# A change to a kernel

A Trainium2 kernel in raw Bass. Each change is traced through the code before it is run; then its result is given, and at the end why.

## The inputs

From the reference program:

~~~python
kernel_name = 'mk_flamingo_gated_d1_seqx_r4_ab3ac4'
~~~

The reference program's inputs, by name, type and shape:

~~~text
x: float32 [4, 512, 512]
ctx_2048: float32 [4, 512, 512]
g_xattn: float32 [1]
g_ffn: float32 [1]
L0_ffn_Wg: float32 [512, 8]
L0_ffn_w1: float32 [8, 512, 2048]
L0_ffn_w2: float32 [8, 2048, 512]
~~~

## The kernel

This version passes the check below. Parts that the changes do not touch are left out, as marked.

~~~python
from contextlib import ExitStack
import concourse.bass as bass
from concourse import mybir
F32 = mybir.dt.float32
F16 = mybir.dt.float16
BF16 = mybir.dt.bfloat16
I32 = mybir.dt.int32
ALU = mybir.AluOpType
ACT = mybir.ActivationFunctionType
X = mybir.AxisListType.X
P = 128
B, T, D = 4, 512, 512
E, F = 8, 2048
S = B * T
C = 640
MT = T // P
NT = S // P
KD = D // P
NF = F // P
NS = C // P
WIDE = 512
FULL = WIDE // P
REST = C - WIDE
PART = 32
# ... lines 25 to 34 left out
GROUPS = ((0, 8), (8, 12), (12, 16))
W1_TILES = (0, 1, 3, 7)
NORMS = ((0, 4), (4, 8), (8, 12), (12, 15), (15, 16))
# ... lines 38 to 40 left out
W_LEAST = 2.0 ** -100
NORM_LEAST = 2.0 ** -60
GATE_SCALE = 2.0 ** 14
# ... lines 44 to 49 stand in the diff
def alone(eng, sem):
    eng.sem_inc(sem, 1)
class Chain:
    def __init__(self, eng, sem, base, steps):
        self.eng, self.sem, self.base, self.steps, self.n = eng, sem, base, steps, 0
    def step(self, ins):
        ins.then_inc(self.sem, 1)
        self.n += 1
        self.eng.wait_ge(self.sem, self.base + self.n)
    def end(self):
        assert self.n == self.steps, (self.n, self.steps)
def build(nc, x, ctx_in, g_xattn, g_ffn, wg, w1, w2, out, xsplit, lists):
    with ExitStack() as stack:
        def sb(name, shape, dt):
            return stack.enter_context(nc.sbuf_tensor(name, shape, dt))
# ... lines 65 to 73 left out
        w1_t = w1.rearrange("e (k p) f -> e p k f", p=P)
# ... lines 75 to 78 left out
        w1_stage = sb("w1_stage", [P, KD, F], F32)
        w2_stage = sb("w2_stage", [P, NF, D], F32)
        w1_split = sb("w1_split", [P, 2, KD, F], F16)
        KB = 256
        region = sb("region", [P, 102 * KB], F32)
        def cut(start_kib, kib, dt=F32):
            piece = region[:, start_kib * KB:(start_kib + kib) * KB]
            return piece if dt == F32 else piece.bitcast(dt)
        w2_split = cut(0, 32, F16).rearrange("p (h f d) -> p h f d", h=2, f=NF)
        hidden = cut(32, 32, F16).rearrange("p (h f c) -> p h f c", h=2, f=NF)
        hidden_rest = cut(64, 8, F16).rearrange("p (h f r c) -> p h f r c", h=2, r=PARTS, f=NF)
        rest_rows = cut(64, 8, F16).rearrange("p (h n) -> p h n", h=2)[:, :, 0:NF * PART]
        xT = cut(72, 10, F16).rearrange("p (j c) -> p j c", j=2 * KD)
        x_slots = cut(82, 10, F16).rearrange("p (s c) -> p s c", s=NS)
# ... lines 93 to 104 left out
        c_most_diag = small[0:JC, 2 * P:2 * P + JC]
        c_most = small[0:JC, 2 * P + JC:2 * P + JC + 1]
        c_deq, c_up, x_deq, x_up = (
# ... lines 108 to 113 stand in the diff
            return piece if dt == F32 else piece.bitcast(dt)
        xqT = [room(8, 8), xqT_odd]
# ... lines 116 to 119 left out
        ident16 = sb("ident16", [P, P], F16)
        before = sb("before", [P, P], F16)
# ... lines 122 to 124 left out
        slot_iota = sb("slot_iota", [P, C], F16)
# ... lines 126 to 142 left out
        std2_b = sb("std2_b", [P, NT], F32)
        rstd_b = sb("rstd_b", [P, NT], F32)
# ... lines 145 to 150 stand in the diff
        marks = sb("marks", [P, NT, 1], F16)
        notes = sb("notes", [P, 2, NT, 2], F32)
# ... lines 153 to 158 left out
        slot_now = sb("slot_now", [P, NT], F32)
        found = sb("found", [P, NS, 3], F32)
        empty = sb("empty", [P, NS], F32)
        row_next = sb("row_next", [P, NS], I32)
        back_next = sb("back_next", [P, NS], I32)
        back_now = sb("back_now", [P, NS], I32)
        unscale_now = sb("unscale_now", [P, 2], F32)
# ... lines 166 to 171 stand in the diff
        spare = sb("spare", [P, 2], F32)
        peak_all = sb("peak_all", [P, 2], F32)
# ... lines 174 to 178 left out
        mm1 = [ps(f"mm1_{i}", [P, 2, 512], F32) for i in range(2)]
        mm2 = [ps(f"mm2_{i}", [P, D], F32) for i in range(2)]
        marks_ps = ps("marks_ps", [P, 512], F32)
        xT_ps = ps("xT_ps", [P, 2 * KD, P], F16)
        def products(f):
            return mm1[0][:, f % 2, :]
# ... lines 185 to 191 left out
        prod = [mm2[0][:, :], mm2[1][:, :]]
        rest_columns = cut(64, 8, F16).rearrange("p (h n) -> p h n", h=2)
        w2_rows = cut(0, 32, F16).rearrange("p (h n) -> p h n", h=2)
        def rest_piece(h, c):
# ... lines 196 to 201 stand in the diff
            return [i0 <= i < i1 for i0, i1 in NORMS].index(True)
        def logits_of(g):
# ... lines 204 to 206 left out
        xT_banks = [xT_ps, mm2[0][:, :].bitcast(F16).rearrange("p (j t) -> p j t", j=2 * KD)]
# ... lines 208 to 211 left out
        place_ps = mm1[0][:, 0, 0:(NT + 1) * E].rearrange("p (i e) -> p i e", i=NT + 1)
# ... lines 213 to 216 left out
        def first_onehot(i):
            if i < FIRST_KEPT:
                return cut(32, 8, F16)[:, i * C:(i + 1) * C]
            return cut(48, 16, F16)[:, (i - FIRST_KEPT) * C:(i - FIRST_KEPT + 1) * C]
        found_ps = marks_ps[:, 0:NS * 3].rearrange("p (s c) -> p s c", s=NS)
        names = """consts_in gains_in w1_in0 w1_in1 w1_in2 w1_in3 w2_in0 w2_in1
        w2_in2 w2_in3 rows_out split_out const_base ident_ready consts tanh_ready prep
        var1 std1_ready centred x_up_ready x_mag_ready x_rounded xT_turned xqT_ready
        ctop ctop_turned ctop_diag ctop_all c_kept c_up_ready c_mag_ready c_rounded
        grammed squared summed sums_read prod_done prod_read mean2 row_squared std2_ready norm_scale xn_ready xn_hi
# ... lines 227 to 233 stand in the diff
        ctx_in_sem = [sem(f"ctx_in{b}") for b in range(B)]
        w1_in = [q[f"w1_in{k}"] for k in range(KD)]
        w2_in = [q[f"w2_in{k}"] for k in range(KD)]
        x_upped = [sem(f"x_upped{b}") for b in range(B)]
        xq_ready = [sem(f"xq_ready{b}") for b in range(B)]
        c_upped = [sem(f"c_upped{b}") for b in range(B)]
        c_ready = [sem(f"c_ready{b}") for b in range(B)]
        split_ready = [sem(f"split_ready{b}") for b in range(B)]
        x_got = [sem(f"x_got{s}") for s in range(NS)]
        acc_got = [sem(f"acc_got{s}") for s in range(NS)]
        xT_in = [sem(f"xT_in{s}") for s in range(NS)]
        rows_back = [sem(f"rows_back{s}") for s in range(NS)]
# ... lines 246 to 249 left out
        def _(sp):
            for b in range(B):
                sp.dma_start(x_all[:, b * MT:(b + 1) * MT, :], x_t[:, b * MT:(b + 1) * MT, :]).then_inc(x_in[b], 16)
                sp.dma_start(ctx[b].rearrange("p (k n) -> p k n", k=KD), ctx_t[b]).then_inc(ctx_in_sem[b], 16)
            def first_w1():
                for k in range(KD):
                    sp.dma_start(w1_stage[:, k, :], w1_t[0, :, k, :]).then_inc(w1_in[k], 16)
            def first_w2():
                for k in range(KD):
                    sp.dma_start(w2_stage[:, WF * k:WF * (k + 1), :],
                                 w2_t[0, :, WF * k:WF * (k + 1), :]).then_inc(w2_in[k], 16)
            def store_split(b, h):
# ... lines 262 to 278 stand in the diff
                for s in range(NS):
                    if s == FULL:
                        sp.wait_ge(q["rest_first"], n)
                        alone(sp, q["sp_passed"])
                        sp.wait_ge(q["rest_more"], n * (PARTS - 1))
                        alone(sp, q["sp_passed"])
                    sp.wait_ge(x_got[s], 16 * n + 16)
                    alone(sp, q["sp_passed"])
                    sp.dma_start_transpose(xT[:, :, s * P:(s + 1) * P], x_slots[:, s, :]).then_inc(xT_in[s], 16)
            def load_w1_part(e, k, after):
                sp.wait_ge(q["w1_lo"], after * KD + k + 1)
                if W1_TILES[k] > 0:
                    alone(sp, q["sp_passed"])
                    sp.wait_ge(q["mm1_done"], after * NF + W1_TILES[k])
                alone(sp, q["sp_passed"])
                sp.dma_start(w1_stage[:, k, :], w1_t[e, :, k, :]).then_inc(w1_in[k], 16)
            def load_w2_part(e, k, after):
                sp.wait_ge(q["w2_lo"], after * NF + WF * (k + 1))
# ... lines 297 to 316 stand in the diff
        @block.gpsimd
        def _(pool):
            for t, v in ((eps4, 4.0 * EPS), (eps_row, 4.0 * D * D * EPS), (unit448, 1.0 / FP8_MAX), (ident32, 0.0), (ones32, 1.0), (ident16, 0.0),
                         (before, 0.0), (ones16, 1.0), (lower_e, 0.0), (spare, 0.0), (zeros, 0.0)):
                last = nc.gpsimd.memset(t[:], v)
            last.then_inc(q["const_base"], 1)
            pool.wait_ge(q["const_base"], 1)
            for t in (ident32, ident16):
                last = nc.gpsimd.affine_select(out=t[:, :], in_=t[:, :], compare_op=ALU.not_equal, fill=1.0, base=0,
                                               pattern=[[-1, P]], channel_multiplier=1)
                if t is ident32:
                    last.then_inc(q["ident_ready"], 1)
            nc.gpsimd.affine_select(out=before[:, :], in_=before[:, :], compare_op=ALU.is_ge, fill=1.0, base=0,
                                    pattern=[[-1, P]], channel_multiplier=1)
            nc.gpsimd.affine_select(out=lower_e[:, :, :], in_=lower_e[:, :, :], compare_op=ALU.is_ge, fill=1.0,
                                    base=0, pattern=[[-1, E], [1, E]], channel_multiplier=0)
# ... lines 333 to 378 left out
            def weight_peak(j, n):
                pool.wait_ge(q[f"peak{j + 1}_in"], n)
                alone(pool, q["pool_passed"])
                nc.gpsimd.partition_all_reduce(peak_all[:, j:j + 1], peak[:, j:j + 1], P,
                                               bass.bass_isa.ReduceOp.max).then_inc(q[f"peak{j + 1}_out"], 1)
            def gather_x(n, first=False):
                pool.wait_ge(q["idx_ready"], n + 1)
                if not first:
# ... lines 387 to 396 stand in the diff
                        acc[:, s, :], None, out_rows,
                        bass.IndirectOffsetOnAxis(ap=row_next[:, s:s + 1], axis=0)).then_inc(acc_got[s], 16)
            def scatter(e, s):
                pool.wait_ge(q["combined"], e * NS + ORDER.index(s) + 2)
                alone(pool, q["pool_passed"])
                pool.indirect_dma_start(
                    out_rows, bass.IndirectOffsetOnAxis(ap=back_now[:, s:s + 1], axis=0), acc[:, s, :], None,
                    bounds_check=S - 1, oob_is_err=False).then_inc(rows_back[s], 16)
# ... lines 405 to 415 stand in the diff
                    need(pool, q["mm1_done"], min(NF, note_after(2 * i + w)))
                    pool.indirect_dma_start(
                        lists, bass.IndirectOffsetOnAxis(ap=goals[:, w, i:i + 1], axis=0), notes[:, w, i, :], None,
                        bounds_check=E * C - 1, oob_is_err=False).then_inc(q["lists_out"], 16)
            pool.wait_ge(q["lists_out"], 16 * 2 * NT)
            pool.dma_start(entries[:, :, :], lists_t[0]).then_inc(q["entries_in"], 16)
            with nc.gpsimd.Fori(0, E - 1) as e:
                weight_peak(0, e + 1)
                pool.wait_ge(q["now_ready"], e * NOW_STEPS + 1)
# ... lines 425 to 439 left out
        def _(pe):
# ... lines 441 to 476 left out
            def router(b, ms=range(MT)):
                for m in ms:
                    i = b * MT + m
                    g = group_of(i)
                    if g == 2:
                        pe.wait_ge(q["xqT_ready"], NT)
                    else:
                        pe.wait_ge(q["c_kept"], B)
                        need(pe, q["logits_read"], min(g, 2))
                    pe.wait_ge(q["xnT_ready"], i + 1)
                    if i == 0:
                        pe.wait_ge(q["consts_in"], 16)
                    bank = mm1[0][:, 1, :] if g >= 2 else spare_ps
                    for k in range(KD):
                        mm = pe.matmul(bank[:, i * E:(i + COPIES) * E], xnT[:, m, k, :],
                                       wg_sb[:, k, :].unsqueeze(1).broadcast_to([P, COPIES, E]),
                                       start=(k == 0), stop=(k == KD - 1), skip_group_check=True)
                    mm.then_inc(q["logits_done"], 1)
            def gram(j, k):
# ... lines 496 to 499 left out
                for c in range(NF):
                    piece = tops[:, c * P:(c + 1) * P]
                    mm = pe.matmul(gram_ps, piece, piece, start=(k == 0 and c == 0), stop=(k == KD - 1 and c == NF - 1),
                                   skip_group_check=True)
                mm.then_inc(q["grammed"], 1)
            def sums(j):
                pe.wait_ge(q["squared"], j + 1)
                pe.matmul(sums_ps, ones32[:, :], squares[:, j:j + 1], start=True, stop=True,
                          skip_group_check=True).then_inc(q["summed"], 1)
            def place(g):
                pe.wait_ge(q["chosen_ready"], g + 1)
                if g == 0:
                    pe.wait_ge(q["xqT_ready"], NT)
                else:
                    pe.wait_ge(q["place_read"], g)
                for j in range(*GROUPS[g]):
                    pe.matmul(place_ps[:, j, :], before[:, :], chosen16[:, j, :], start=(j == 0), stop=False,
                              skip_group_check=True)
                    mm = pe.matmul(place_ps[:, j + 1:NT + 1, :], ones16[:, :],
# ... lines 519 to 540 stand in the diff
            spread_tops(1)
            gram(0, 0)
# ... lines 543 to 589 left out
            attend(3, [3])
            turn_norm(2, [3])
# ... lines 592 to 615 stand in the diff
                        for wh, xh in PASSES:
                            pe.matmul(rest1_flat[:, bass.ds(f * PART, PART)], w1_split[:, wh, k, bass.ds(f * P, P)],
                                      xT[:, xh * KD + k, bass.ds(c * PART + WIDE, PART)],
                                      start=(k == 0 and wh + xh == 0), stop=(k == KD - 1 and wh == 1))
# ... lines 620 to 623 left out
            def first_rows():
                wide = F // PARTS
                for k in range(KD):
                    for wh, xh in PASSES:
                        for g in range(PARTS):
                            mm = pe.matmul(rest1_flat[PART * g:PART * (g + 1), :], xT[:, xh * KD + k, WIDE:WIDE + PART],
# ... lines 630 to 632 left out
            def turn_rows():
                for hh in range(2):
                    for j in range(NF // PARTS):
                        mm = pe.transpose(rest_turns[:, hh, j, :], rest_rows[:, hh, P * j:P * (j + 1)], ident16[:, :])
# ... lines 637 to 667 left out
            def small_rest(e, last):
# ... lines 669 to 673 left out
                for j in range(NF // PARTS):
                    for hh, wh in PASSES:
                        for g in range(PARTS):
                            f = g * (NF // PARTS) + j
                            mm = pe.matmul(rest2[PART * g:PART * (g + 1), :], hidden_rest[:, hh, f, 0, :],
                                           w2_split[:, wh, f, :], start=(j == 0 and hh + wh == 0),
                                           stop=(j == NF // PARTS - 1 and hh == 1))
                mm.then_inc(q["rest2_done"], 1)
            def large_rest(e, last):
# ... lines 683 to 687 left out
                second(e, 1, last, NF // 2, NF)
                pe.wait_ge(q["rest2_read"], e + 1)
                pe.wait_ge(q["rest_lo"], e * PARTS + PARTS + 1)
                second_rest(0, True)
# ... lines 692 to 701 stand in the diff
                            if f == 0 and wh + xh == 0:
# ... lines 703 to 713 stand in the diff
                    no_rest(e, last)
                with pe.Else():
                    some_rest(e, last)
                    with pe.If(load <= WIDE + PART):
                        small_rest(e, last)
                    with pe.Else():
                        large_rest(e, last)
# ... lines 721 to 729 stand in the diff
                return x_all[:, b * MT + m, :]
            def split_w1(n, k):
                act.wait_ge(q["scale1_ready"], n + 1)
                if isinstance(n, int) and k >= 2:
                    act.wait_ge(q["prod_done"], 3 * MT)
                nc.scalar.activation(w1_split[:, 0, k, :], w1_stage[:, k, :], ACT.Copy,
                                     scale=w_scale[:, 0:1]).then_inc(q["w1_hi"], 1)
# ... lines 737 to 742 left out
            def centre(b):
                act.wait_ge(q["var1"], b + 1)
                need(act, q["xT_turned"], (b - 1) * MT)
                for m in range(MT):
                    last = nc.scalar.activation(xq[b % 2][:, m * D:(m + 1) * D], x_tile(b, m), ACT.Identity,
                                                bias=mv[:, b % 2, m, 0:1], scale=-1.0)
                last.then_inc(q["centred"], 1)
            def by_parts(b, ms, scales):
                for j in range(ms[0] * KD, (ms[-1] + 1) * KD):
                    last = nc.scalar.activation(xq[b % 2][:, j * P:(j + 1) * P], xq[b % 2][:, j * P:(j + 1) * P], ACT.Copy,
# ... lines 753 to 809 left out
            def copy_norm(b, ms):
                for m in ms:
                    need(act, q["logits_done"], (b - 1) * MT + m + 1)
                    act.wait_ge(q["xnT_turned"], b * MT + m + 1)
                    nc.scalar.activation(xnT[:, m, :, :], turn_ns[m % 2], ACT.Copy).then_inc(q["xnT_ready"], 1)
            def halve(b, h):
# ... lines 816 to 818 left out
                nc.scalar.activation(xn_split[:, half, 0, :], xn[:, half, :], ACT.Copy).then_inc(q["xn_hi"], 1)
            def keep_logits(g):
                tiles = slice(*GROUPS[g])
                act.wait_ge(q["logits_done"], GROUPS[g][1])
                nc.scalar.activation(logits[:, tiles, :], logits_of(g)[:, tiles, :], ACT.Copy).then_inc(q["logits_read"], 1)
            def exponents():
                act.wait_ge(q["exp_in"], 1)
# ... lines 826 to 833 stand in the diff
            first_root(0)
            centre(0)
# ... lines 836 to 934 left out
            copy_norm(3, [1])
            halve(3, 0)
# ... lines 937 to 955 stand in the diff
                    else:
                        act.wait_ge(q["rest_more"], e * (PARTS - 1) + c)
                    act.wait_ge(q["rest_lo"], e * PARTS + c + 1)
                    nc.scalar.activation(rest_piece(0, c), rest1, ACT.Relu).then_inc(q["rest_hi"], 1)
                    if c == 0:
                        act.wait_ge(q["rest_turned"], e + 1)
                        act.wait_ge(q["rest_lo"], e * PARTS + 2)
                        for hh in range(2):
                            ins = nc.scalar.activation(
                                hidden_rest[:, hh, :, 0, :].rearrange("p (g j) c -> p g j c", g=PARTS),
                                rest_turns[:, hh, :, :].rearrange("p j (g c) -> p g j c", g=PARTS), ACT.Copy)
                        ins.then_inc(q["rest_kept"], 1)
# ... lines 968 to 976 stand in the diff
            dve.sem_inc(q["hidden_done"], 2)
            dve.sem_inc(q["combined"], 1)
# ... lines 979 to 992 left out
            def row_stats(b):
                dve.wait_ge(x_in[b], 16)
                need(dve, q["var1"], b)
                for m in range(MT):
                    last = V.bn_stats(bn[:, m, :], x_tile(b, m))
                prep.step(last)
                need(dve, q["centred"], b - 1)
                for m in range(MT):
                    last = V.bn_aggr(mv[:, b % 2, m, :], bn[:, m, :])
# ... lines 1002 to 1071 left out
            def norm_scale(g):
                tiles = slice(*NORMS[g])
                dve.wait_ge(q["std2_ready"], g + 1)
                dve.wait_ge(q["mean2"], g + 1)
                prep.step(V.reciprocal(std2_b[:, tiles], std_b[:, tiles]))
                prep.step(V.scalar_tensor_tensor(std2_b[:, tiles], row_square[:, tiles], D * EPS, std2_b[:, tiles], ALU.add,
                                                 ALU.mult))
                prep.step(V.scalar_tensor_tensor(std2_b[:, tiles], std_b[:, tiles], 0.25 / D, std2_b[:, tiles], ALU.mult,
                                                 ALU.add))
                prep.step(V.reciprocal(rstd_b[:, tiles], std2_b[:, tiles]))
                V.tensor_tensor(shift[:, tiles], neg_mean[:, tiles], rstd_b[:, tiles], ALU.mult).then_inc(q["norm_scale"], 1)
# ... lines 1083 to 1091 left out
            def first_scale(j):
                u = unit[:, j:j + 1]
                dve.wait_ge(q["summed"], j + 1)
                V.tensor_scalar(u, sums_ps, NORM_LEAST * NORM_LEAST, None, ALU.max).then_inc(q["sums_read"], 1)
                dve.wait_ge(q["sums_read"], j + 1)
                prep.step(V.tensor_scalar(u.bitcast(I32), u.bitcast(I32), 1, None, ALU.logical_shift_right))
                prep.step(V.tensor_scalar(u.bitcast(I32), u.bitcast(I32), float(HALF_BIAS), None, ALU.add))
                prep.step(V.tensor_scalar(u.bitcast(I32), u.bitcast(I32), EXPONENT, None, ALU.bitwise_and))
                V.tensor_scalar(w_unscale[:, j:j + 1], u, 1.0 / NORM_TOP, None, ALU.mult)
                prep.step(V.reciprocal(w_scale[:, j:j + 1], u))
                V.tensor_scalar(w_scale[:, j:j + 1], w_scale[:, j:j + 1], NORM_TOP, None,
                                ALU.mult).then_inc(q[f"scale{j + 1}_ready"], 1)
                dve.wait_ge(q[f"scale{j + 1}_ready"], 1)
# ... lines 1105 to 1135 left out
            def choose(g):
                i0, i1 = GROUPS[g]
                n, tiles = i1 - i0, slice(i0, i1)
                dve.wait_ge(q["logits_read"], g + 1)
                dve.wait_ge(q["xT_turned"], (B - 1) * MT)
                if g == 0:
                    dve.wait_ge(q["consts"], 1)
                logit = logits[:, tiles, :]
                mine, other = over(logit, E), logit.unsqueeze(2).broadcast_to([P, n, E, E])
                lower = lower_e[:, :, :].unsqueeze(1).broadcast_to([P, n, E, E])
                prep.step(V.tensor_tensor(above[:, tiles], other, mine, ALU.subtract))
                prep.step(V.scalar_tensor_tensor(equal[:, tiles], above[:, tiles], 0.0, lower, ALU.is_equal, ALU.mult))
                prep.step(V.scalar_tensor_tensor(above[:, tiles], above[:, tiles], 0.0, equal[:, tiles], ALU.is_gt, ALU.add))
                prep.step(V.tensor_reduce(chosen[:, tiles, :], above[:, tiles], X, ALU.add))
                V.tensor_scalar(chosen16[:, tiles, :], chosen[:, tiles, :], 2.0, None,
                                ALU.is_lt).then_inc(q["chosen_ready"], 1)
                prep.step(V.tensor_scalar(chosen[:, tiles, :], chosen[:, tiles, :], 2.0, None, ALU.is_lt))
            def first_places(g):
                tiles = slice(*GROUPS[g])
# ... lines 1155 to 1175 stand in the diff
            def places():
                dve.wait_ge(q["place_read"], len(GROUPS))
                prep.step(V.scalar_tensor_tensor(chosen[:, :, :], place_ps[:, 0:NT, :], float(C), chosen[:, :, :],
# ... lines 1179 to 1184 stand in the diff
                V.tensor_tensor(prob[:, :, :], logits[:, :, :], over(row_a[:, :], E), ALU.subtract).then_inc(q["exp_in"], 1)
            def gates():
                dve.wait_ge(q["exp_out"], 1)
                prep.step(V.tensor_reduce(row_a[:, :], prob[:, :, :], X, ALU.add))
# ... lines 1189 to 1192 left out
            def notes_of_rows():
# ... lines 1194 to 1196 left out
                for w in range(2):
                    here = here_gates[:, w, :, :]
                    prep.step(V.tensor_tensor(here, codes[:, :, :], over(code_of[:, w, :], E), ALU.is_equal))
                    prep.step(V.tensor_tensor(here, here, prob[:, :, :], ALU.mult))
                    V.tensor_reduce(notes[:, w, :, 1], here, X, ALU.add)
# ... lines 1202 to 1210 stand in the diff
                V.tensor_scalar(empty[:, :], entries[:, :, 0], 0.0, SKIP, ALU.is_equal, ALU.mult)
                ch.step(V.tensor_scalar(row_next[:, :], entries[:, :, 0], -1.0, 0.0, ALU.add, ALU.max))
                V.scalar_tensor_tensor(back_next[:, :], entries[:, :, 0], -1.0, empty[:, :], ALU.add,
                                       ALU.add).then_inc(q["idx_ready"], 1)
# ... lines 1215 to 1287 left out
            choose(0)
            residual(3, [3])
# ... lines 1290 to 1319 stand in the diff
                                           w2_split[:, 0, f, :], ALU.mult, ALU.subtract).then_inc(q["w2_lo"], 1)
                    if not last:
                        ins = peak_w1(n, f)
                        if f == NF - 1:
                            ins.then_inc(q["peaked"], 1)
                            dve.wait_ge(q["peaked"], e * 2 + 1)
                            w_peak(n, 0)
                def combine(s):
                    dve.wait_ge(q["mm2_done"], e * FULL + s + 1)
                    V.scalar_tensor_tensor(acc[:, s, :], mm2[s % 2][:, :], gate_now[:, s:s + 1], acc[:, s, :],
                                           ALU.mult, ALU.add).then_inc(q["combined"], 1)
                def low_rest(c):
                    dve.wait_ge(q["rest_hi"], e * PARTS + c + 1)
                    V.scalar_tensor_tensor(rest_piece(1, c), rest1, 0.0, rest_piece(0, c),
                                           ALU.max, ALU.subtract).then_inc(q["rest_lo"], 1)
# ... lines 1335 to 1372 left out
                if not last:
                    peak_w2(n, 2)
                    peak_w2(n, 3).then_inc(q["peaked"], 1)
                    dve.wait_ge(q["peaked"], e * 2 + 2)
# ... lines 1377 to 1383 left out
                if not last:
                    w_scales(n, 1, e * 2 * SCALE_STEPS + SCALE_STEPS)
# ... lines 1386 to 1392 stand in the diff
def kernel(**inputs):
    import numpy as np
# ... lines 1395 to 1407 left out
~~~

## The check

Each version is built for the chip and then run in the instruction-level simulator with its race detector on. The run must end, and the outputs must be finite and agree with the reference within bounds. A version can fail by a data race, a semaphore race, a deadlock, NaN or inf, wrong values, a read of memory that it has not written, or a refusal by the build. The simulator fills memory that was never written with NaN and refuses most reads of bytes that still belong to an earlier tile.

## Change 1, to the kernel above

~~~diff
--- before.py
+++ after.py
@@ -44,6 +44,8 @@
 SKIP = 4096.0
 FREE_NOTES = 4
 COPIES = 16
+SOON = 3 * MT
+QUADS = F // WIDE
 def need(eng, sem, value):
     if not isinstance(value, int) or value > 0:
         eng.wait_ge(sem, value)
@@ -108,6 +110,9 @@
             small[:, 3 * P + j * B * JC:3 * P + (j + 1) * B * JC].rearrange("p (b j) -> p b j", b=B) for j in range(4))
         x_top = small[:, 5 * P:5 * P + JC]
         c_top = small[:, 6 * P:6 * P + JC]
+        early_xT = cut(0, 2, F16).rearrange("p (j c) -> p j c", j=2 * KD)
+        early_x = cut(2, 2, F16)
+        early_rows = cut(64, 8, F16).rearrange("p (h f) -> p h f", h=2)
         rooms = w1_split[:, :, :, :].rearrange("p h k f -> p (h k f)").bitcast(F32)
         def room(start_kib, kib, dt=F32):
             piece = rooms[:, start_kib * KB:(start_kib + kib) * KB]
@@ -145,6 +150,7 @@
         squares = sb("squares", [P, 2], F32)
         chosen16 = sb("chosen16", [P, NT, E], F16)
         loads = sb("loads", [P, E], I32)
+        lack = sb("lack", [P, 2], F32)
         row_a = sb("row_a", [P, NT], F32)
         codes = sb("codes", [P, NT, E], F32)
         first_code = sb("first_code", [P, E], F32)
@@ -166,6 +172,7 @@
         gate_now = sb("gate_now", [P, NS], F32)
         gate_rest = sb("gate_rest", [P, 2], F32)
         is_small = sb("is_small", [P, E], F32)
+        room_used = sb("room_used", [P, E], F32)
         top1 = sb("top1", [P, NF], F32)
         top2 = sb("top2", [P, KD], F32)
         peak = sb("peak", [P, 2], F32)
@@ -196,6 +203,11 @@
             if c == 0:
                 return rest_rows[:, h, :].rearrange("p (f c) -> p f c", f=NF)
             return hidden_rest[:, h, :, c, :]
+        early_banks = [mm1[1][:, 0, :], mm1[1][:, 1, :], mm2[1][:, :], mm1[1][:, 0, :]]
+        def columns_from(e):
+            return P if isinstance(e, int) and e == 0 else 0
+        def early_piece(j):
+            return j % 2, slice((j // 2) * 2 * KD, (j // 2 + 1) * 2 * KD)
         def group_of(i):
             return [i0 <= i < i1 for i0, i1 in GROUPS].index(True)
         def norm_of(i):
@@ -227,7 +239,7 @@
         xnT_turned xnT_ready logits_done logits_read exp_in exp_out chosen_ready rows_found placed place_read loads_ready listed
         notes_ready zeros_in lists_out entries_in pool_passed dve_passed pe_passed onehot_ready found_done idx_ready
         peak1_in peak1_out peak2_in peak2_out scale1_ready scale2_ready scaling
-        peaked now_ready w1_hi w1_lo w2_hi w2_lo mm1_done hidden_hi hidden_done mm2_done combined
+        peaked now_ready w1_hi w1_lo w2_hi w2_lo mm1_done hidden_hi hidden_done early_onehot early_found early_row early_done early_hi early_lo early_back early_kept split_late mm2_done combined
         turned_slots sp_passed rest_first rest_turned rest_kept rest_more rest_hi rest_lo rest2_done rest2_read rest_sum""".split()
         q = {n: sem(n) for n in names}
         x_in = [sem(f"x_in{b}") for b in range(B)]
@@ -262,17 +274,18 @@
                 sp.wait_ge(split_ready[b], h + 1)
                 half = slice(h * MT // 2, (h + 1) * MT // 2)
                 sp.dma_start(xsplit_t[b][:, half, :], xn_split[:, half, :, :].rearrange("p m h d -> p m (h d)")).then_inc(
-                    q["split_out"], 16)
+                    q["split_late" if b == B - 1 else "split_out"], 16)
             def store_rows(b):
                 sp.wait_ge(q["prod_read"], (b + 1) * MT)
                 sp.dma_start(out_t[b], x_all[:, b * MT:(b + 1) * MT, :]).then_inc(q["rows_out"], 16)
             first_w1()
             sp.wait_ge(q["prod_done"], 2 * MT)
             first_w2()
-            for b in range(B):
+            for b in range(B - 1):
                 store_split(b, 0)
                 store_split(b, 1)
                 store_rows(b)
+            store_rows(B - 1)
             def turn_slots(n):
                 sp.wait_ge(q["mm1_done"], n * NF)
                 alone(sp, q["sp_passed"])
@@ -297,20 +310,27 @@
                 alone(sp, q["sp_passed"])
                 sp.dma_start(w2_stage[:, WF * k:WF * (k + 1), :],
                              w2_t[e, :, WF * k:WF * (k + 1), :]).then_inc(w2_in[k], 16)
+            load_w1_part(1, 0, 0)
+            store_split(B - 1, 0)
+            store_split(B - 1, 1)
             sp.wait_ge(x_got[FULL - 1], 16)
             alone(sp, q["sp_passed"])
-            load_w1_part(1, 0, 0)
+            sp.wait_ge(q["w1_lo"], 2)
+            sp.dma_start(w1_stage[:, 1, :], w1_t[1, :, 1, :]).then_inc(w1_in[1], 16)
             sp.wait_ge(x_got[FULL], 16)
             sp.dma_start_transpose(xT[:, :, FULL * P:NS * P], x_slots[:, FULL, :]).then_inc(xT_in[FULL], 16)
-            def weights(e):
-                load_w1_part(e + 1, 1, e)
+            def weights(e, first=False):
+                if not first:
+                    load_w1_part(e + 1, 1, e)
                 load_w1_part(e + 1, 2, e)
                 load_w2_part(e + 1, 0, e)
                 load_w1_part(e + 1, 3, e)
                 for k in range(1, KD):
                     load_w2_part(e + 1, k, e)
                 turn_slots(e + 1)
-            with nc.sync.Fori(0, E - 2) as e:
+            weights(0, True)
+            load_w1_part(2, 0, 1)
+            with nc.sync.Fori(1, E - 2) as e:
                 weights(e)
                 load_w1_part(e + 2, 0, e + 1)
             weights(E - 2)
@@ -387,10 +407,17 @@
                     for s in range(NS):
                         pool.wait_ge(xT_in[s], 16 * n)
                 alone(pool, q["pool_passed"])
-                for s in range(NS):
+                for s in range(1 if first else 0, NS):
                     pool.indirect_dma_start(
                         x_slots[:, s, :], None, xsplit,
                         bass.IndirectOffsetOnAxis(ap=row_next[:, s:s + 1], axis=0)).then_inc(x_got[s], 16)
+            def gather_early():
+                pool.wait_ge(q["early_row"], 1)
+                pool.wait_ge(q["split_out"], 32 * (B - 1))
+                pool.wait_ge(q["rows_out"], 16 * B)
+                pool.indirect_dma_start(
+                    early_x, None, xsplit[0:SOON * P, :],
+                    bass.IndirectOffsetOnAxis(ap=row_next[:, 0:1], axis=0)).then_inc(x_got[0], 16)
             def gather_acc():
                 for s in range(NS):
                     pool.indirect_dma_start(
@@ -405,11 +432,11 @@
             def note_after(j):
                 return (j - FREE_NOTES) * 4 // 7 + 1
             nc.gpsimd.partition_all_reduce(spare[:, 0:1], spare[:, 1:2], P, bass.bass_isa.ReduceOp.max)
-            pool.wait_ge(q["split_out"], 32 * B)
+            gather_early()
+            pool.wait_ge(q["split_late"], 32)
             gather_x(0, first=True)
             pool.wait_ge(q["zeros_in"], 16)
             pool.wait_ge(q["notes_ready"], 1)
-            pool.wait_ge(q["rows_out"], 16 * B)
             gather_acc()
             for i in range(NT):
                 for w in range(2):
@@ -519,22 +546,58 @@
                                    chosen16[:, j:j + 1, :].broadcast_to([P, NT - j, E]), start=False,
                                    stop=(j == NT - 1), skip_group_check=True)
                 mm.then_inc(q["placed"], 1)
+            def find_early():
+                for i in range(SOON):
+                    pe.wait_ge(q["early_onehot"], i + 1)
+                    if i == 0:
+                        pe.wait_ge(q["sums_read"], 2)
+                    mm = pe.matmul(found_ps[:, 0, 0:1], first_onehot(i)[:, 0:P], marks[:, i, 0:1],
+                                   start=(i == 0), stop=(i == SOON - 1), skip_group_check=True)
+                mm.then_inc(q["early_found"], 1)
             def find_rows(i0, i1):
+                pe.wait_ge(q["early_row"], 1)
                 for i in range(i0, i1):
                     pe.wait_ge(q["onehot_ready"], i + 1)
-                    if i == 0:
-                        pe.wait_ge(q["sums_read"], 2)
-                    for s in range(NS):
+                    for s in range(1, NS):
                         mm = pe.matmul(found_ps[:, s, 0:1], first_onehot(i)[:, s * P:(s + 1) * P], marks[:, i, 0:1],
-                                       start=(i == 0 and s == 0), stop=(i == NT - 1), skip_group_check=True)
+                                       start=False, stop=(i == NT - 1), skip_group_check=True)
                     mm.then_inc(q["found_done"], 1)
             def turn_slots(s, into):
                 pe.wait_ge(x_got[s], 16)
                 if s >= 2:
                     pe.wait_ge(xT_in[s - 2], 16)
+                rows = early_x if s == 0 else x_slots[:, s, :]
                 for j in range(2 * KD):
-                    mm = pe.transpose(into[:, j, :], x_slots[:, s, j * P:(j + 1) * P], ident16[:, :])
+                    mm = pe.transpose(into[:, j, :], rows[:, j * P:(j + 1) * P], ident16[:, :])
                 mm.then_inc(q["turned_slots"], 1)
+            def early_product(n, ks):
+                if 0 in ks:
+                    if n == 0:
+                        pe.wait_ge(xT_in[0], 16)
+                        pe.wait_ge(q["prod_read"], NT)
+                        pe.wait_ge(q["w1_hi"], KD)
+                        pe.wait_ge(q["w1_lo"], KD)
+                    if n == QUADS - 1:
+                        pe.wait_ge(q["early_lo"], 1)
+                for k in ks:
+                    for wh, xh in ((0, 0), (0, 1), (1, 0)):
+                        mm = pe.matmul(early_banks[n], early_xT[:, xh * KD + k, :],
+                                       w1_split[:, wh, k, n * WIDE:(n + 1) * WIDE],
+                                       start=(k == 0 and wh + xh == 0), stop=(k == KD - 1 and wh == 1),
+                                       skip_group_check=True)
+                if KD - 1 in ks:
+                    mm.then_inc(q["early_done"], 1)
+            def turn_early(j):
+                h, fs = early_piece(j)
+                if j < 2:
+                    pe.wait_ge(xT_in[FULL - 2 + j], 16)
+                    pe.wait_ge(q["early_lo"], QUADS)
+                else:
+                    pe.wait_ge(q["early_kept"], j - 1)
+                for t in range(2 * KD):
+                    f = fs.start + t
+                    mm = pe.transpose(xT_banks[j % 2][:, t, :], early_rows[:, h, f * P:(f + 1) * P], ident16[:, :])
+                mm.then_inc(q["early_back"], 1)
             turn_tops(0)
             spread_tops(0)
             turn_tops(1)
@@ -592,24 +655,30 @@
             router(2, [0, 1])
             place(0)
             sums(1)
-            router(2, [2])
+            router(2, [2, 3])
             turn_norm(3, [0])
-            router(2, [3])
             turn_norm(3, [1])
             router(3, [0])
+            place(1)
             turn_norm(3, [2])
             router(3, [1])
-            place(1)
             turn_norm(3, [3])
+            find_early()
             router(3, [2, 3])
-            find_rows(0, 7)
+            find_rows(0, SOON)
+            turn_slots(0, xT_banks[0])
+            early_product(0, (0, 1))
             place(2)
-            find_rows(7, 16)
-            turn_slots(0, xT_banks[0])
+            early_product(0, (2, 3))
+            find_rows(SOON, NT)
+            early_product(1, range(KD))
             turn_slots(1, xT_banks[1])
             turn_slots(2, xT_banks[0])
+            early_product(2, range(KD))
             turn_slots(3, xT_banks[1])
+            early_product(3, range(KD))
             PASSES = ((0, 0), (0, 1), (1, 0))
+            EARLY_TURNS = (2, 3, 5, 6)
             def first_rest(c):
                 with nc.tensor.Fori(0, NF) as f:
                     for k in range(KD):
@@ -692,10 +761,13 @@
                 with nc.tensor.Fori(1, NF) as f:
                     second_rest(f, False)
                 end_loop("rest2_done")
-            def expert(e, last):
+            def first(e):
+                at = columns_from(e)
                 for s in range(FULL):
                     pe.wait_ge(xT_in[s], 16 * e + 16)
                 for f in range(NF):
+                    if at > 0 and f in EARLY_TURNS:
+                        turn_early(EARLY_TURNS.index(f))
                     pe.wait_ge(q["hidden_done"], e * NF + f + 1)
                     for k in range(KD):
                         for wh, xh in PASSES:
@@ -703,11 +775,12 @@
                                 pe.wait_ge(q["w1_hi"], e * KD + k + 1)
                             if f == 0 and wh == 1:
                                 pe.wait_ge(q["w1_lo"], e * KD + k + 1)
-                            mm = pe.matmul(products(f), w1_split[:, wh, k, f * P:(f + 1) * P], xT[:, xh * KD + k, 0:WIDE],
+                            mm = pe.matmul(products(f)[:, at:WIDE], w1_split[:, wh, k, f * P:(f + 1) * P],
+                                           xT[:, xh * KD + k, at:WIDE],
                                            start=(k == 0 and wh + xh == 0), stop=(k == KD - 1 and wh == 1))
                     mm.then_inc(q["mm1_done"], 1)
-                    if f == 1:
-                        load = pe.value_load(loads[0:1, bass.ds(e, 1)], min_val=0, max_val=S)
+            def rest_of(e, last):
+                load = pe.value_load(loads[0:1, bass.ds(e, 1)], min_val=0, max_val=S)
                 second(e, 0, last)
                 pe.wait_ge(xT_in[FULL], 16 * e + 16)
                 with pe.If(load <= WIDE):
@@ -721,9 +794,12 @@
                 second(e, 2, last)
                 second(e, 3, last)
             pe.wait_ge(q["loads_ready"], 1)
+            first(0)
+            pe.wait_ge(q["early_kept"], QUADS)
             with nc.tensor.Fori(0, E - 1) as e:
-                expert(e, False)
-            expert(E - 1, True)
+                rest_of(e, False)
+                first(e + 1)
+            rest_of(E - 1, True)
         @block.scalar
         def _(act):
             def x_tile(b, m):
@@ -826,8 +902,18 @@
                 nc.scalar.activation(prob[:, :, :], prob[:, :, :], ACT.Exp).then_inc(q["exp_out"], 1)
             def first_columns(s):
                 act.wait_ge(q["turned_slots"], s + 1)
-                nc.scalar.activation(xT[:, :, s * P:(s + 1) * P], xT_banks[s % 2][:, :, :],
-                                     ACT.Copy).then_inc(xT_in[s], 16)
+                if s == 0:
+                    act.wait_ge(q["rows_out"], 16 * B)
+                columns = early_xT if s == 0 else xT[:, :, s * P:(s + 1) * P]
+                nc.scalar.activation(columns, xT_banks[s % 2][:, :, :], ACT.Copy).then_inc(xT_in[s], 16)
+            def early_high(n):
+                act.wait_ge(q["early_done"], n + 1)
+                nc.scalar.activation(early_rows[:, 0, n * WIDE:(n + 1) * WIDE], early_banks[n],
+                                     ACT.Relu).then_inc(q["early_hi"], 1)
+            def keep_early(j):
+                h, fs = early_piece(j)
+                act.wait_ge(q["early_back"], j + 1)
+                nc.scalar.activation(hidden[:, h, fs, 0:P], xT_banks[j % 2][:, :, :], ACT.Copy).then_inc(q["early_kept"], 1)
             act.dma_start(gains[:, 0:1], g_xattn.unsqueeze(0).broadcast_to([P, 1])).then_inc(q["gains_in"], 16)
             act.dma_start(gains[:, 1:2], g_ffn.unsqueeze(0).broadcast_to([P, 1])).then_inc(q["gains_in"], 16)
             gain()
@@ -937,19 +1023,28 @@
             copy_norm(3, [2, 3])
             halve(3, 1)
             keep_logits(2)
+            first_columns(0)
             exponents()
-            first_columns(0)
+            early_high(0)
             first_columns(1)
+            early_high(1)
             first_columns(2)
             first_columns(3)
-            def expert(e, last):
+            early_high(2)
+            early_high(3)
+            def first_half(e):
+                at = columns_from(e)
                 for f in range(NF):
                     act.wait_ge(q["mm1_done"], e * NF + f + 1)
-                    nc.scalar.activation(hidden[:, 0, f, 0:WIDE], products(f), ACT.Relu).then_inc(q["hidden_hi"], 1)
+                    nc.scalar.activation(hidden[:, 0, f, at:WIDE], products(f)[:, at:WIDE],
+                                         ACT.Relu).then_inc(q["hidden_hi"], 1)
                     if f == 0:
                         act.wait_ge(q["scale2_ready"], e + 1)
                     nc.scalar.activation(w2_split[:, 0, f, :], w2_stage[:, f, :], ACT.Copy,
                                          scale=w_scale[:, 1:2]).then_inc(q["w2_hi"], 1)
+                    if at > 0 and f + 1 in EARLY_KEPT:
+                        keep_early(EARLY_KEPT.index(f + 1))
+            def second_half(e, last):
                 for c in range(PARTS):
                     if c == 0:
                         act.wait_ge(q["rest_first"], e + 1)
@@ -968,9 +1063,12 @@
                 if not last:
                     for s in range(KD):
                         split_w1(e + 1, s)
+            EARLY_KEPT = (3, 4, 6, 7)
+            first_half(0)
             with nc.scalar.Fori(0, E - 1) as e:
-                expert(e, False)
-            expert(E - 1, True)
+                second_half(e, False)
+                first_half(e + 1)
+            second_half(E - 1, True)
         @block.vector
         def _(dve):
             V = nc.vector
@@ -1155,21 +1253,34 @@
                 dve.wait_ge(q["placed"], g + 1)
                 prep.step(V.scalar_tensor_tensor(slot_now[:, tiles], place_ps[:, tiles, 0], float(C), chosen[:, tiles, 0],
                                                  ALU.is_lt, ALU.mult))
-                V.scalar_tensor_tensor(slot_now[:, tiles], place_ps[:, tiles, 0], 1.0, slot_now[:, tiles], ALU.add,
+                if g == 1:
+                    prep.step(V.tensor_scalar(lack[:, 0:1], place_ps[:, NT, 0:1], -1.0, float(P), ALU.mult, ALU.add))
+                    prep.step(V.tensor_scalar(lack[:, 0:1], lack[:, 0:1], 0.0, None, ALU.max))
+                    prep.step(V.tensor_scalar(lack[:, 1:2], lack[:, 0:1], 1.0, None, ALU.add))
+                base = lack[:, 1:2] if g == 2 else 1.0
+                V.scalar_tensor_tensor(slot_now[:, tiles], place_ps[:, tiles, 0], base, slot_now[:, tiles], ALU.add,
                                        ALU.mult).then_inc(q["place_read"], 1)
                 dve.wait_ge(q["place_read"], g + 1)
-            def first_onehots(i0, i1):
+            def early_onehots(i0, i1):
                 for i in range(i0, i1):
                     if i == 0:
                         dve.wait_ge(q["consts"], 1)
                         dve.wait_ge(q["xT_turned"], NT)
                     elif i == FIRST_KEPT:
                         dve.wait_ge(q["prod_done"], NT)
-                    V.tensor_scalar(first_onehot(i), slot_iota[:, :], slot_now[:, i:i + 1], None,
+                    V.tensor_scalar(first_onehot(i)[:, 0:P], slot_iota[:, 0:P], slot_now[:, i:i + 1], None,
+                                    ALU.is_equal).then_inc(q["early_onehot"], 1)
+            def first_onehots(i0, i1):
+                for i in range(i0, i1):
+                    V.tensor_scalar(first_onehot(i)[:, P:C], slot_iota[:, P:C], slot_now[:, i:i + 1], None,
                                     ALU.is_equal).then_inc(q["onehot_ready"], 1)
+            def early_row():
+                dve.wait_ge(q["early_found"], 1)
+                V.tensor_scalar(row_next[:, 0:1], found_ps[:, 0, 0:1], -1.0, 0.0, ALU.add, ALU.max).then_inc(q["early_row"], 1)
             def first_rows():
                 dve.wait_ge(q["found_done"], NT)
-                V.tensor_scalar(row_next[:, :], found_ps[:, :, 0], -1.0, 0.0, ALU.add, ALU.max).then_inc(q["idx_ready"], 1)
+                V.tensor_scalar(row_next[:, 1:NS], found_ps[:, 1:NS, 0], -1.0, 0.0, ALU.add,
+                                ALU.max).then_inc(q["idx_ready"], 1)
                 prep.step(V.tensor_scalar(empty[:, :], found_ps[:, :, 0], 0.0, SKIP, ALU.is_equal, ALU.mult))
                 V.scalar_tensor_tensor(back_next[:, :], found_ps[:, :, 0], -1.0, empty[:, :], ALU.add,
                                        ALU.add).then_inc(q["rows_found"], 1)
@@ -1179,6 +1290,7 @@
                                                  ALU.is_lt, ALU.mult))
                 prep.step(V.scalar_tensor_tensor(codes[:, :, :], place_ps[:, 0:NT, :], 1.0,
                                                  first_code[:, :].unsqueeze(1).broadcast_to([P, NT, E]), ALU.add, ALU.add))
+                prep.step(V.tensor_scalar(codes[:, SOON:NT, 0], codes[:, SOON:NT, 0], lack[:, 0:1], None, ALU.add))
                 prep.step(V.tensor_tensor(codes[:, :, :], codes[:, :, :], chosen[:, :, :], ALU.mult))
             def powers():
                 prep.step(V.tensor_reduce(row_a[:, :], logits[:, :, :], X, ALU.max))
@@ -1202,9 +1314,16 @@
                 prep.step(V.tensor_scalar(unused[:, :, :], code_of[:, :, :], 0.0, 2 * SKIP, ALU.is_equal, ALU.mult))
                 V.scalar_tensor_tensor(goals[:, :, :], code_of[:, :, :], -1.0, unused[:, :, :], ALU.add,
                                        ALU.add).then_inc(q["notes_ready"], 1)
+            def early_low(n):
+                dve.wait_ge(q["early_hi"], n + 1)
+                rows = slice(n * WIDE, (n + 1) * WIDE)
+                V.scalar_tensor_tensor(early_rows[:, 1, rows], early_banks[n], 0.0, early_rows[:, 0, rows],
+                                       ALU.max, ALU.subtract).then_inc(q["early_lo"], 1)
             def list_loads():
-                V.tensor_scalar(is_small[:, :], place_ps[:, NT, :], float(WIDE + PART), None, ALU.is_le)
-                V.tensor_copy(loads[:, :], place_ps[:, NT, :]).then_inc(q["loads_ready"], 1)
+                V.tensor_copy(room_used[:, 1:E], place_ps[:, NT, 1:E])
+                prep.step(V.tensor_scalar(room_used[:, 0:1], place_ps[:, NT, 0:1], lack[:, 0:1], None, ALU.add))
+                V.tensor_scalar(is_small[:, :], room_used[:, :], float(WIDE + PART), None, ALU.is_le)
+                V.tensor_copy(loads[:, :], room_used[:, :]).then_inc(q["loads_ready"], 1)
             def read_list(n):
                 ch = Chain(dve, q["listed"], (n - 1) * FIND_STEPS, FIND_STEPS)
                 dve.wait_ge(q["entries_in"], 16 * n + 16)
@@ -1290,30 +1409,37 @@
             norm_mean(4)
             first_places(0)
             norm_scale(3)
+            norm_scale(4)
+            choose(1)
+            early_onehots(0, 8)
+            first_scale(1)
+            first_places(1)
+            early_onehots(8, SOON)
             first_onehots(0, 2)
-            norm_scale(4)
-            first_scale(1)
-            first_onehots(2, 6)
-            choose(1)
+            early_row()
             low_rows(3, 0)
-            first_onehots(6, 7)
-            first_places(1)
-            first_onehots(7, 12)
+            first_onehots(2, 8)
             low_rows(3, 1)
             choose(2)
+            first_onehots(8, SOON)
+            first_places(2)
+            first_onehots(SOON, NT)
             powers()
-            first_places(2)
-            first_onehots(12, 16)
             first_rows()
             places()
             list_loads()
             gates()
+            early_low(0)
+            early_low(1)
             notes_of_rows()
+            early_low(2)
+            early_low(3)
             def expert(e, last):
                 n = e + 1
+                at = columns_from(e)
                 for f in range(NF):
                     dve.wait_ge(q["hidden_hi"], e * NF + f + 1)
-                    V.scalar_tensor_tensor(hidden[:, 1, f, 0:WIDE], products(f), 0.0, hidden[:, 0, f, 0:WIDE],
+                    V.scalar_tensor_tensor(hidden[:, 1, f, at:WIDE], products(f)[:, at:WIDE], 0.0, hidden[:, 0, f, at:WIDE],
                                            ALU.max, ALU.subtract).then_inc(q["hidden_done"], 1)
                     dve.wait_ge(q["w2_hi"], e * NF + f + 1)
                     V.scalar_tensor_tensor(w2_split[:, 1, f, :], w2_stage[:, f, :], w_scale[:, 1:2],
@@ -1386,7 +1512,8 @@
                     low_w1(n, 2)
                     low_w1(n, 3)
                 combine(3)
-            with nc.vector.Fori(0, E - 1) as e:
+            expert(0, False)
+            with nc.vector.Fori(1, E - 1) as e:
                 expert(e, False)
             expert(E - 1, True)
 _INS = ["x", "ctx_2048", "g_xattn", "g_ffn", "L0_ffn_Wg", "L0_ffn_w1", "L0_ffn_w2"]
~~~

### Trace

1. Hunks in order.
 - Constants: `SOON = 12`, `QUADS = 4`.
 - Views: `early_xT` (region KiB 0–2), `early_x` (2–4), `early_rows` (64–72).
 - New tensors `lack` [P,2] and `room_used` [P,E].
 - `early_banks` = mm1[1] bank 0, mm1[1] bank 1, mm2[1], mm1[1] bank 0.
 - Nine new semaphores, `split_late` among them.
 - SP: the batch 3 split store moves behind `load_w1_part(1, 0, 0)`; w1 part 1 is loaded earlier; trip 0 is peeled.
 - Pool: `gather_early` for slot tile 0; `gather_x` first handles s = 1..4.
 - PE: `find_early`, early products, turn-backs, and the expert split into `first` and `rest_of`.
 - ACT: `early_high`, `keep_early`, two halves per expert.
 - DVE: the lack shift, split onehots, `early_row`, `early_low`, expert 0 peeled.

2. Can slot tile 0 name a row outside `xsplit[0:SOON * P, :]`? After `place(1)`, column NT of `place_ps` holds expert 0's count over tiles 0–11. `lack` becomes max(0, 128 − count). For g = 2 the base is lack + 1, so the first row of tiles 12–15 has at least 128 slots before it. If count = 100, lack = 28 and that row gets one-based slot 129. Could the shift pass C? It is positive only when count < 128. Then count + lack = 128, and at most 512 rows follow, so the last slot is 640 = C. The bound holds exactly.

3. Do the lists use the same shift? `codes[:, SOON:NT, 0]` gains `lack[:, 0:1]` before the multiply by chosen, so gates land on the shifted slots. `room_used[:, 0:1]` includes lack and feeds `loads` and `is_small`. Holes have found = 0, so `empty` sends their scatter index out of bounds. The three writes of `lack` are `prep.step`s, as is the write of `room_used[:, 0:1]`. That step follows the copy of columns 1..7 on the same Vector queue. The Trainium skill calls that queue strict FIFO, so waiting on the later instruction covers the copy.

4. Accumulation in the `marks_ps` bank. `find_early` uses `start=(i == 0)` after `sums_read` 2, then accumulates column 0 through i = 11. `find_rows` always has `start=False`. By the Trainium skill's PSUM page the first start cleared the bits of the whole bank, so columns for s = 1..4 are overwritten at i = 0 and added afterwards. Can DVE read this bank while PE writes it? `find_rows` begins with `pe.wait_ge(q["early_row"], 1)`, and that increment sits on the read. The final read waits for `found_done` 16.

5. A cycle before the first expert? DVE `choose(1)` needs logits through tile 11, and PE runs `router(2, [2, 3])` first. DVE `first_places(1)` needs `placed` 2; PE reaches it after tile 12's router, whose normalisation depends on `norm_scale(3)`, already issued. `find_early` needs twelve early onehots, all before DVE `early_row`. `low_rows(3, 0)` now follows `early_row`; the printed PE steps up to `find_early` use the transposed norm, not the low split. The left-out ACT and helper bodies do not settle every wait.

6. Onward: `find_rows(0, 12)` needs `choose(2)` to pass, since `first_onehots(8, SOON)` follows it. `choose(2)` needs `router(3, [2, 3])`, earlier on PE. PE then needs `x_got[0]`. Pool waits for `early_row` 1, `split_out` 96 and `rows_out` 64; SP issues three split pairs and all four row stores, giving exactly 96 and 64. ACT `first_columns(0)` precedes `exponents`, and PE needs its copy before `place(2)`, which `powers` needs before `exp_in`. No edge runs backwards. `early_product(3)` needs `early_lo` 1, DVE's after `gates`; the exponents behind it precede `early_high(0)` on ACT. This also terminates.

7. DMA overlap. The batch 3 split store writes rows 1536–2047, while the early gather reads rows 0–1535. Pool waits for `split_late` 32 before the full gathers; only two DMAs add to it. `early_x` and `early_xT` overlay w2_split. The `rows_out` 64 waits on both Pool and ACT protect them from row stores, which indicates x_all lies there. ACT writes w2_split f = 0 only after `early_high(3)`, hence after `early_done` 4, when every reader of `early_xT` is finished. f = 2,3 cover `early_x`, read by `turn_slots(0)` long before.

8. Early banks. Product 0 waits for `xT_in[0]`, behind ACT `keep_logits(2)`, and for `prod_read` 16. Products 1 and 2 use different banks. Product 3 reuses bank 0 after `early_lo` 1, which follows `early_hi` 1, so both readers are finished. DVE waits for ACT per bank, so those reads do not collide. `place(2)` between the halves of product 0 is in mm1[0], a separate bank.

9. Turn-backs. At f = 2 PE waits for `xT_in[2]` and `early_lo` 4, then writes xT_ps. ACT keeps it after f = 2. At f = 3 mm2[0] waits for `xT_in[3]`. At f = 5 and 6 the waits are `early_kept` 1 and 2; ACT satisfies them after f = 2 and f = 3. Is there a cycle through `hidden_done`? f = 5 needs 6 = 2 + 4, so DVE must finish f = 0..3, which needs ACT's work for f = 3 only. Pieces j = 0..3 fill h = 0,1 for f 0–7, then 8–15, the complete columns 0:128. PE waits for `early_kept` 4 before `second`.

10. Region 64–72 has one open point: which prep tensors occupied it is in left-out lines. By `early_high(0)`, `place(2)` has passed, so both `low_rows(3, ...)` were issued. The batch 3 split DMA is not ordered with it, though. If xn_split were there it would race; nothing printed puts it there. ACT's later rest write follows `keep_early(3)`, so `turn_early` has finished reading.

11. Later experts. PE runs `first(0)`, then for e = 0..6 `rest_of(e)` and `first(e+1)`, then `rest_of(7)`. ACT matches. DVE runs 0, 1..6, 7. SP runs weights 0, then e = 1..5, then 6, with part 0 for e + 2 between. Part 1's early load waits for `w1_lo` 2, so its stage has been read. Expert 0 reads xT from column 128 only. Expert 1's gather finds `xT_in[0]` at 16 as required.

12. Build limits: `lack` and `room_used` are tens of bytes, and F16 transpose outputs match their F16 banks. Five prep steps are added, while the prep chain's declaration is left out, so no assertion can be inferred. No printed line fails. The riskiest access is ACT's write of `early_rows`, whose late readers `turn_early` closes through `early_back`, while its earlier occupant stays unseen. The forecast is a pass, with a data race there as the main alternative.

Verdict before the run: it passes the check (chance of passing: 68 in 100).

### Result

The version passed the check.

## Why change 1 passed

A near version failed with a data race:

~~~text
RaceCondition: Single-core race (core 0)
WRITE(room_used) without proper synchronization with prior op WRITE(room_used) which is DVE instruction #252, but this WRITE is only synchronized with DVE instructions through #251.
Prior Instruction I-4467 : DVE TensorCopy wait:S[prep]>=107 out=[dt.float32@room_used_set:[[8, 128], [1, 8]]] in=[dt.float32@mm1_0_set+128:[[1024, 128], [1, 8]]] 
[cut]
~~~

From that version to this one:

~~~diff
--- before.py
+++ after.py
@@ -1321,5 +1321,5 @@
                                        ALU.max, ALU.subtract).then_inc(q["early_lo"], 1)
             def list_loads():
-                V.tensor_copy(room_used[:, :], place_ps[:, NT, :])
+                V.tensor_copy(room_used[:, 1:E], place_ps[:, NT, 1:E])
                 prep.step(V.tensor_scalar(room_used[:, 0:1], place_ps[:, NT, 0:1], lack[:, 0:1], None, ALU.add))
                 V.tensor_scalar(is_small[:, :], room_used[:, :], float(WIDE + PART), None, ALU.is_le)
~~~

The break that the near version shows is in `list_loads`, where two neighbouring DVE instructions write `room_used`. In the near version, `V.tensor_copy(room_used[:, :], place_ps[:, NT, :])` wrote all eight columns and carried no increment. The `tensor_scalar` after it then wrote column 0 again with no wait between them.

The message names that pair: a WRITE of `room_used` against I-4467, a DVE TensorCopy with output `[1, 8]`. That copy is DVE instruction #252, and the later write was synchronized only through #251.

Here the copy writes `room_used[:, 1:E]`, which is columns 1 to 7, and the `tensor_scalar` writes `room_used[:, 0:1]`. The two writes share no bytes, so no order between them is needed.

The next instruction, into `is_small`, reads all eight columns. The `prep.step` around the `tensor_scalar` comes before it and waits for that later instruction on the same queue. The run accepts this as covering the copy too.

The deciding rule comes from the message: overlapping writes by two DVE instructions need a completed wait or an explicit drain between them, and program order is not enough. The Trainium skill's VectorE page measures the related read-after-write hazard, not this write pair. What the near version would do on a chip is not run.

The trace in hindsight. Step 3 came closest: it takes the copy as "columns 1..7" and covers the later read through the `prep` wait. It never states that the two writes are disjoint, which is the point the near version broke. Step 12 instead ranks the write of `early_rows` as riskiest.

The recounts hold: nine semaphores, slot 129 for a count of 100, the bound 640, `split_out` 96, `rows_out` 64, `hidden_done` 6 = 2 + 4, and five added prep steps.

Steps 5, 7, 10 and 12 lean on left-out lines. The pass settles, for the simulator, that the unseen waits hold and that no race arises over KiB 64–72; it does not show what lay there before.

To carry over. When a change splits the filling of a small DVE tensor into a bulk copy and a patched column, check that the two outputs are disjoint or have a completed wait between them, and that the first reader waits behind both.
